# A change to a kernel

A Trainium2 kernel in raw Bass for eight cores. Each change is traced through the code before it is run; then its result is given, and at the end why.

## The inputs

From the reference program:

~~~python
kernel_name = 'mk_vit_tower_cls_d4_tok_img1024_r4_60f518'
~~~

The reference program's inputs, by name, type and shape, before any split over the cores:

~~~text
x: float32 [4, 5, 128, 128]
cls_tok: float32 [1, 1, 256]
L0_tok_W: float32 [320, 256]
L0_tok_gamma: float32 [256]
L0_attn_WQ: float32 [1024, 256]
L0_attn_bQ: float32 [1024]
L0_attn_WK: float32 [1024, 256]
L0_attn_bK: float32 [1024]
L0_attn_WV: float32 [1024, 256]
L0_attn_bV: float32 [1024]
L0_attn_WO: float32 [256, 1024]
L0_attn_bO: float32 [256]
L0_attn_Wg: float32 [1024, 256]
L0_attn_bg: float32 [1024]
L0_attn_alpha_logit: float32 [16, 64]
L0_attn_ln_gamma: float32 [256]
L0_attn_ln_beta: float32 [256]
L0_ffn_w1_shared: float32 [256, 1024]
L0_ffn_w2_shared: float32 [1024, 256]
L0_ffn_w1_routed: float32 [8, 256, 1024]
L0_ffn_w2_routed: float32 [8, 1024, 256]
L0_ffn_w_router: float32 [256, 8]
L1_attn_W_qkv: float32 [3072, 256]
L1_attn_b_qkv: float32 [3072]
L1_attn_W_o: float32 [256, 1024]
L1_attn_b_o: float32 [256]
L1_ffn_Wg: float32 [16, 256]
L1_ffn_W1: float32 [16, 256, 256]
L1_ffn_b1: float32 [16, 256]
L1_ffn_W2: float32 [16, 256, 256]
L1_ffn_b2: float32 [16, 256]
L1_ffn_W3: float32 [16, 256, 256]
L1_ffn_b3: float32 [16, 256]
L2_attn_Wq: float32 [256, 256]
L2_attn_Wk: float32 [256, 256]
L2_attn_Wv: float32 [256, 256]
L2_ffn_classifier_weight: float32 [40, 256]
L2_ffn_e_score_correction_bias: float32 [40]
L2_ffn_gate_up_proj: float32 [40, 256, 256]
L2_ffn_down_proj: float32 [32, 256, 128]
L3_attn_W_in: float32 [256, 1024]
L3_attn_W_delta: float32 [512, 512]
L3_attn_b_delta: float32 [512]
L3_attn_W_B: float32 [512, 16]
L3_attn_W_C: float32 [512, 16]
L3_attn_A_log: float32 [512, 16]
L3_attn_D_param: float32 [512]
L3_attn_W_out: float32 [512, 256]
L3_ffn_gate_w: float32 [8, 256]
L3_ffn_gate_b: float32 [8]
L3_ffn_w1: float32 [8, 1024, 256]
L3_ffn_b1: float32 [8, 1024]
L3_ffn_w2: float32 [8, 256, 1024]
L3_ffn_b2: float32 [8, 256]
~~~

## The kernel

This version passes the check below. Parts that the changes do not touch are left out, as marked.

~~~python
from contextlib import ExitStack
import numpy as np
import concourse.bass as bass
from concourse import mybir
P = 128
D = 256
C = D // P
CORES = 8
B = 4
N = 257
T = N + 1
OWN = 130
PRE = N - OWN
PF = 320
EPS = 1e-5
# ... lines 16 to 18 left out
SCW = SC0 + SC1
EMIN, EMAX = -8, 128
NEXP = EMAX - EMIN + 1
# ... lines 22 to 24 left out
HP = 8
A0_W = 4 * C * P + D + 4 + P
A1_W = 3 * C * P + D + 3 + P
A2_W = QUADS * 2 * C * P
DI, NS, KT = 512, 16, 4
class Ffn:
    def __init__(self, name, units, mt, gated, experts, rows, top, width, ahead, lag, up_load, dn_load):
# ... lines 32 to 37 left out
        self.up_w, self.dn_w = mats * C * mt * P, mt * D
# ... lines 39 to 46 left out
FFNS = [Ffn("f0", 9, 8, False, 8, 9, 2, T, 1, 0, 1, 1), Ffn("f1", 16, 2, True, 16, 16, 4, T, 3, 6, 2, 4),
        Ffn("f2", 32, 1, True, 40, 33, 6, T, 5, 11, 4, 8), Ffn("f3", 8, 8, False, 8, 8, 1, OWN, 1, 0, 1, 1)]
def columns(*parts):
    at, table = 0, {}
    for n, w in parts:
# ... lines 52 to 62 stand in the diff
LOADS += [("a3_in", 0, 2048), ("a3_delta", 0, 2048), ("a3_bcout", 0, 128 + 1024)] + FFNS[3].loads()
PLACE = {(what, which): k for k, (what, which, _) in enumerate(LOADS)}
WR_AT, WR_W = {}, 0
for _f in FFNS:
    WR_AT[_f.name] = WR_W
# ... lines 68 to 70 left out
def build(nc, dram, out):
# ... lines 72 to 78 left out
    with ctx:
        def sb(name, shape, dtype=f32):
            return ctx.enter_context(nc.sbuf_tensor(name, shape, dtype))
        sems = {}
        def sem(name):
            if name not in sems:
                assert len(sems) < 157, sorted(sems)
                sems[name] = ctx.enter_context(nc.semaphore(name))
            return sems[name]
        HT = sb("HT", [P, C, T])
        HO = sb("HO", [P, C, OWN])
        XN = sb("XN", [P, C, T])
        XN2 = sb("XN2", [P, C, T])
        XC = sb("XC", [P, C, T])
        SQ = sb("SQ", [P, C, T])
# ... lines 94 to 99 stand in the diff
        route_vals, route_repl = (sb(f"route_{x}", [P, TILES, EXPERTS + 8]) for x in ("vals", "repl"))
        route_top8, route_red = sb("route_top8", [P, TILES, 8]), sb("route_red", [P, 4, TILES])
        route_grp, route_grpr = (sb(f"route_{x}", [P, TILES, 10]) for x in ("grp", "grpr"))
        cwt = sb("cwt", [P, T])
        ring = sb("ring", [P, RING, RING_W])
        region = (nc.sbuf_base + 31) // 32 * 32
        class Arena:
            def __init__(self, at):
                self.at = at
            def take(self, name, *shape, dtype=f32, rows=P):
                t = nc.alloc_sbuf_tensor_at(name, [P] + list(shape), dtype, offset=region + 4 * self.at)
                self.at += (int(np.prod(shape)) + 7) // 8 * 8
                assert region + 4 * self.at <= nc.sbuf_usable_end, (name, self.at)
                return t[tuple([slice(0, rows)] + [slice(None)] * len(shape))]
        ps = ctx.enter_context(nc.psum_tensor("ps", [P, 8, BANK], f32))
        def const(name):
            a, b = CONSTS[name]
            return consts[:, a:b]
# ... lines 118 to 124 stand in the diff
            return row.unsqueeze(1).broadcast_to([row.shape[0], n, row.shape[1]])
        def raw(what, which=0):
            k = PLACE[what, which]
            return ring[:, k % RING, 0:LOADS[k][2]]
        def loaded(eng, what, which=0):
            k = PLACE[what, which]
# ... lines 131 to 137 stand in the diff
            count = high_count = 0
            def __init__(self, src, dst, ready, w=T, scale=1.0, eps=0, gamma=None, hi=None):
                self.src, self.dst, self.ready, self.parts = src, dst, ready, list(enumerate(parts(w)))
                self.scale, self.eps, self.gamma, self.hi = scale, eps, gamma, hi
                self.n, self.first_high = Norm.count + 1, Norm.high_count + 1
                Norm.count += len(self.parts)
                Norm.high_count += len(self.parts) * (hi is not None)
            def done(self, i=-1):
                return sem("ln_out"), self.n + i % len(self.parts)
            def high(self):
                return sem("ln_hi"), self.first_high + len(self.parts) - 1
            def pe(self, pe):
                pe.wait_ge(*self.ready)
                for i, c in self.parts:
                    for k in range(C):
                        mm = pe.matmul(ps[:, i, 0:c.stop - c.start], mean_mat, self.src[:, k, c], start=(k == 0), stop=(k == C - 1))
                    mm.then_inc(sem("ln_mean"), 1)
                keep_clock(pe, 2)
                for i, c in self.parts:
                    pe.wait_ge(sem("ln_sq"), self.n + i)
                    for k in range(C):
# ... lines 159 to 168 stand in the diff
                    act.activation(SQ[:, 0, c], ps[:, 2 + i, 0:c.stop - c.start], ACT.Ln, bias=epsc[:, self.eps:self.eps + 1], scale=self.scale).then_inc(sem("ln_log"), 1)
                for i, c in self.parts:
                    act.wait_ge(sem("ln_log"), self.n + i)
                    act.activation(SQ[:, 1, c], SQ[:, 0, c], ACT.Exp, scale=-0.5).then_inc(sem("ln_rstd"), 1)
            def scaled(self, dve, to, i, c):
                dve.wait_ge(sem("ln_rstd"), self.n + i)
                rstd = SQ[:, 1, c]
                if self.gamma is None:
                    return dve.tensor_tensor(to[:, :, c], XC[:, :, c], over(rstd, C), ALU.mult)
                for k in range(C):
                    ins = dve.scalar_tensor_tensor(to[:, k, c], XC[:, k, c], self.gamma[:, k:k + 1], rstd, ALU.mult, ALU.mult)
                return ins
            def dve(self, dve):
                for i, c in self.parts:
                    dve.wait_ge(sem("ln_mean"), self.n + i)
                    dve.tensor_tensor(XC[:, :, c], self.src[:, :, c], over(ps[:, i, 0:c.stop - c.start], C), ALU.subtract).then_inc(sem("ln_cent"), 1)
                if self.hi is not None:
                    for i, c in self.parts:
                        self.scaled(dve, self.hi, i, c).then_inc(sem("ln_hi"), 1)
                for i, c in self.parts:
                    self.scaled(dve, self.dst, i, c).then_inc(sem("ln_out"), 1)
        def ready_table(act, func):
            act.activation(epsc[:, 4:5], epsc[:, 0:1], func)
# ... lines 192 to 208 left out
                    mm = pe.matmul(out, w[0], x[1], start=False, stop=(k == len(pairs) - 1))
            return mm
        ar = Arena(floor)
        xt = ar.take("xt", 3, D)
        wtok = ar.take("wtok", 3, D)
# ... lines 214 to 225 stand in the diff
                for k in range(3):
# ... lines 227 to 233 stand in the diff
            dve.memset(epsc[:, 0:1], EPS).then_inc(sem("ln_eps"), 1)
# ... lines 235 to 244 stand in the diff
            dve.wait_ge(*tok_norm.done())
            cls_column(dve).then_inc(sem("h0"), 1)
        n0 = Norm(HT, XN, (sem("h0"), 1), scale=1.0 + EPS, eps=1, gamma=vec("ln_gamma"))
        ar = Arena(floor)
# ... lines 249 to 251 left out
        powt, powr = ar.take("powt", HP, NEXP), ar.take("powr", HP, NEXP)
        lga = ar.take("lga", 4, HP)
# ... lines 254 to 258 left out
        at0 = [ar.take(f"at0{i}", SCW) for i in range(2)]
        vt0 = [ar.take(f"vt0{i}", 2, P) for i in range(2)]
        og0 = ar.take("og0", N)
        rs0 = ar.take("rs0", 2, T)
        lastp, lastv, vl0 = ar.take("lastp", 2), ar.take("lastv", 1), ar.take("vl0", 2)
        E0 = -EMIN
        def R(e):
# ... lines 266 to 271 stand in the diff
                s = n % 2
                pe.wait_ge(sem("pair_wl"), n + 1)
                if n:
                    pe.wait_ge(sem("a0_vg"), n)
# ... lines 276 to 278 left out
                def feature_major(bank, i):
                    for k in range(C):
                        mm = split3(pe, ps[:, bank, 0:T], [x[:, (i * C + k) * P:(i * C + k + 1) * P] for x in w],
# ... lines 282 to 324 left out
            def mix(n):
                pe.wait_ge(sem("pair_vsb"), n + 1)
                if n == HP - 1:
                    keep_clock(pe, 10)
                pe.wait_ge(sem("pair_added"), n + 1)
                pe.matmul(ps[:, 3, 0:1], const("headones"), lastp[:, n % 2:n % 2 + 1], start=True, stop=True).then_inc(sem("a0_last"), 1)
                for h in range(2):
# ... lines 332 to 334 left out
                    mm = pe.matmul(o[:, P:N], v[:, 1, :], at0[h][:, SC0:SCW], start=False, stop=True)
                mm.then_inc(sem("pair_o"), 1)
            def output(n):
                if n == HP - 1:
                    keep_clock(pe, 4)
# ... lines 340 to 344 left out
            keep_clock(pe, 5, bank=6)
            scores(0)
            project(1)
            for n in range(HP):
                mix(n)
                if n + 1 < HP:
                    scores(n + 1)
                output(n)
# ... lines 353 to 380 stand in the diff
            def split(n):
                loaded(act, "a0", n)
                if n >= 2:
                    act.wait_ge(sem("a0_proj"), 2 * n - 2)
# ... lines 385 to 392 stand in the diff
                act.wait_ge(*n0.done(i))
                for k in range(C):
                    ins = act.activation(xs[0][:, k, c], XN[:, k, c], ACT.Identity, bias=vec("ln_beta")[:, k:k + 1])
                ins.then_inc(sem("pair_xh"), 1)
# ... lines 397 to 403 stand in the diff
                act.activation(q0[n % 2], ps[:, 0, 0:N], ACT.Identity, bias=w[:, 1280:1281]).then_inc(sem("a0_q"), 1)
                act.activation(k0[n % 2], ps[:, 1, 0:N], ACT.Identity, bias=w[:, 1281:1282]).then_inc(sem("pair_qk"), 1)
                act.wait_ge(sem("a0_proj"), 2 * n + 2)
                act.activation(g0[n % 2], ps[:, 2, 0:N], ACT.Silu, bias=w[:, 1283:1284]).then_inc(sem("a0_vg"), 1)
# ... lines 408 to 411 left out
            ready_table(act, ACT.Ln)
        def a0_dve(dve):
# ... lines 414 to 417 left out
            n0.dve(dve)
            for i, c in n0.parts:
                dve.wait_ge(*n0.done(i))
                for k in range(C):
                    ins = dve.tensor_scalar(XN2[:, k, c], XN[:, k, c], vec("ln_beta")[:, k:k + 1], None, ALU.add)
                ins.then_inc(sem("a0_xn"), 1)
            for i, c in n0.parts:
                dve.wait_ge(sem("a0_xn"), i + 1)
                dve.wait_ge(sem("pair_xh"), i + 1)
# ... lines 427 to 440 stand in the diff
                bq, bk = (raw("a0", n)[:, 1280 + x:1281 + x] for x in range(2))
                def view(bank, w):
                    return ps[:, bank, 0:2 * P].rearrange("p (a b) -> p a b", b=w)
                def powered(to, x, bias, power):
                    return dve.scalar_tensor_tensor(to, x, bias, power, ALU.add, ALU.mult)
                dve.wait_ge(sem("a0_pow"), n + 1)
                dve.wait_ge(sem("a0_q"), n + 1)
                powered(q16, view(0, 16), bq, over(up[:, E0 - 8:E0 + 8], 16))
                powered(q32, view(0, 64)[:, :, 32:64], bq, over(up[:, E0:E0 + 32], 4))
                dve.wait_ge(sem("pair_qk"), n + 1)
                powered(kB, view(1, 32), bk, over(down[:, R(24):R(24) + 32], 8))
                powered(kA, view(1, 32)[:, :, 0:16], bk, over(down[:, R(8):R(8) + 16], 8))
                dve.tensor_tensor(lastp[:, n % 2:n % 2 + 1], q[:, N - 1:N], k[:, N - 1:N], ALU.mult)
                powered(k32, view(1, 64)[:, :, 0:32], bk, over(down[:, R(32):R(32) + 32], 4)).then_inc(sem("a0_prep"), 1)
            def tokens(n):
# ... lines 456 to 458 left out
                dve.tensor_tensor(vt0[n % 2], ps[:, 7, 0:2 * P].rearrange("p (a b) -> p a b", b=P), over(w[:, 1284:1284 + P], 2), ALU.add)\
                    .then_inc(sem("pair_vsb"), 1)
            def mask(n):
                dve.wait_ge(sem("pair_s"), 2 * n + 2)
                for h in range(2):
                    dve.copy_predicated(at0[h], const("causal").bitcast(u32), ps[:, 4 + h, 0:SCW]).then_inc(sem("a0_at"), 1)
# ... lines 465 to 473 left out
            def add(n):
                dve.wait_ge(sem("pair_y"), n + 1)
                for d in range(C):
                    ins = dve.tensor_tensor(HT[:, d, 0:N], HT[:, d, 0:N], ps[:, 3 + 3 * d, 0:N], ALU.add)
# ... lines 478 to 483 stand in the diff
            for n in range(HP):
                gate(n)
                if n + 2 < HP:
                    split(n + 2)
# ... lines 488 to 495 left out
        def a0_pool(pool):
            for h in range(2):
                pool.memset(at0[h], 0.0).then_inc(sem("a0_zero"), 1)
            for n in range(HP):
                up, down = powt[:, n, :], powr[:, n, :]
                pool.wait_ge(sem("a0_pow"), n + 1)
                pool.wait_ge(sem("a0_q"), n + 1)
                q, k = q0[n % 2], k0[n % 2]
                pool.tensor_tensor(q64, q[:, 0:2 * P].rearrange("p (a b) -> p a b", b=P)[:, :, 64:P], over(up[:, E0:E0 + 64], 2), ALU.mult)
                pool.tensor_tensor(q128, q[:, P:N], up[:, E0:E0 + P + 1], ALU.mult)
                pool.wait_ge(sem("pair_qk"), n + 1)
                pool.tensor_tensor(k64, k[:, 0:2 * P].rearrange("p (a b) -> p a b", b=P)[:, :, 0:64], over(down[:, R(64):R(64) + 64], 2), ALU.mult)
                pool.tensor_tensor(k128, k[:, 0:2 * P].rearrange("p (a b) -> p a b", b=P), over(down[:, R(P):R(P) + P], 2), ALU.mult)\
                    .then_inc(sem("a0_prepg"), 1)
        h_a0 = (sem("pair_added"), HP + 1)
        class Layer:
            steps = preset = 0
            all = []
            def __init__(self, f, src, ready):
# ... lines 515 to 517 left out
                self.norm = Norm(src, XN, ready, w=f.width, hi=xs[0] if f.split else None)
# ... lines 519 to 529 left out
            def sem(self, n):
                return sem(f"ff_{n}")
            def total(self, n):
                f, p = self.f, self.p
                every, plain, split = f.units * f.groups, not f.gated, f.split
                return {"xs": len(parts(f.width)) * split, "wuhi": every * split, "wu": every * split, "wdhi": f.units * f.dn_parts * split, "wd": f.units * f.dn_parts * split,
# ... lines 536 to 542 left out
            def wait(self, eng, n, v):
                if v > 0:
                    eng.wait_ge(*self.at(n, v))
# ... lines 546 to 552 left out
            def logits_pe(self, pe):
# ... lines 554 to 556 left out
                for j, t0 in enumerate(self.tiles):
                    for k in range(C):
                        mm = pe.matmul(ps[:, f.route_bank, j * 40:j * 40 + f.experts], XN[:, k, t0:t0 + P], self.wr[:, k, :], start=(k == 0), stop=(k == C - 1))
                mm.then_inc(self.sem("logits"), 1)
            def turn(self, pe):
                self.wait(pe, "cw", 1)
                for j, t0 in enumerate(self.tiles):
                    mm = pe.transpose(ps[0:self.f.rows, self.f.route_bank + 1, t0:t0 + P], self.cw[:, j, 0:self.f.rows], ident)
# ... lines 565 to 572 left out
            def weight_row(self, eng, u):
                for i, (a, b, tile) in enumerate(self.chunks):
                    if a <= u < b:
                        self.wait(eng, f"rows{i}", 16)
                        return tile[:, u - a, :]
            def hidden(self, pe, u, g):
# ... lines 579 to 585 left out
                for i in range(2):
                    a, m = (i, g) if f.gated else (0, 2 * g + i)
                    for k in range(C):
                        col = ((a * C + k) * f.mt + m) * P
                        if not f.split:
                            mm = pe.matmul(self.bank(u * f.groups + g, i), raw("f3_up", u)[:, col:col + P], XN[:, k, 0:w], start=(k == 0), stop=(k == C - 1))
                            continue
                        mm = split3(pe, self.bank(u * f.groups + g, i), [x[:, col:col + P] for x in self.wu[u % self.slots]],
                                    [x[:, k, 0:w] for x in xs], k == 0, k == C - 1)
                return mm
            def first_hidden(self, pe):
                f, w = self.f, self.f.width
                jobs = []
                for i in range(2):
                    a, m = (i, 0) if f.gated else (0, i)
                    cols = [((a * C + k) * f.mt + m) * P for k in range(C)]
                    jobs.append((self.bank(0, i), [([x[:, c:c + P] for x in self.wu[0]], [x[:, k, 0:w] for x in xs]) for k, c in enumerate(cols)]))
                def low_ready():
                    self.logits_pe(pe)
                    self.wait(pe, "xs", len(parts(w)))
# ... lines 606 to 635 left out
            def tokens_dve(self, dve):
# ... lines 637 to 641 left out
                for i, c in enumerate(parts(w)):
                    dve.wait_ge(*self.norm.done(i))
                    dve.tensor_tensor(xs[1][:, :, c], XN[:, :, c], xs[0][:, :, c].bitcast(f32), ALU.subtract).then_inc(self.sem("xs"), 1)
# ... lines 645 to 678 left out
            def route_act(self, act):
                e = self.f.experts
                if self.p in ("f0", "f2"):
                    self.wait(act, "shifted", 1)
                    act.activation(self.prob[:, :, 0:e], self.lg[:, :, 0:e], ACT.Exp).then_inc(self.sem("prob"), 1)
                if self.p == "f1":
                    self.wait(act, "logits", 1)
                    act.activation(self.lg[:, :, 0:e], self.logits(), ACT.Exp, scale=-1.0).then_inc(self.sem("prob"), 1)
            def route_dve(self, dve):
# ... lines 688 to 690 left out
                scale = spread(red[:, 2, :], e)
# ... lines 692 to 699 left out
                if self.p == "f0":
                    yield from self.normaliser(dve, pr)
                    yield from st(dve, dve.tensor_tensor(value, pr, scale, ALU.mult))
# ... lines 703 to 705 left out
                    last = dve.tensor_tensor(x[:, :, 1:e + 1], x[:, :, 1:e + 1], scale, ALU.mult)
                if self.p == "f1":
# ... lines 708 to 718 left out
                    last = dve.scalar_tensor_tensor(x[:, :, 0:e], x[:, :, 0:e], 2.5, scale, ALU.mult, ALU.mult)
                if self.p == "f2":
                    yield from self.normaliser(dve, pr)
                    yield from st(dve, dve.tensor_tensor(pr, pr, scale, ALU.mult))
                    yield from st(dve, dve.tensor_tensor(value, pr, over(vec("score_b"), nt), ALU.add))
# ... lines 724 to 728 left out
                if self.p == "f3":
                    yield from st(dve, dve.tensor_tensor(value, logits, over(vec("gate_b"), nt), ALU.add))
                    yield from self.top(dve, 1, e, v, r)
                    last = dve.tensor_tensor(x[:, :, 0:e], chosen, value, ALU.not_equal)
# ... lines 733 to 737 left out
        class Gated(Layer):
# ... lines 739 to 752 left out
            def bank(self, G, i):
# ... lines 754 to 765 left out
            def pe(self, pe):
# ... lines 767 to 769 left out
                for s in self.steps_range():
                    o = s - f.lag - 3
                    for g in range(f.groups):
                        G = s * f.groups + g
# ... lines 774 to 781 left out
                keep_clock(pe, 4, bank=0)
            def output(self, pe, o):
# ... lines 784 to 788 left out
                if self.p == "f1" and o == 0:
                    for d in range(C):
                        pe.matmul(ps[:, 4 + d, 0:w], vec("f1_b2")[0:16, d * P:(d + 1) * P], self.cwt, start=True, stop=False)
                fresh, final = o == 0 and self.p != "f1", o == f.units - 1
                for d in range(C):
                    for m in range(f.mt):
                        mm = split3(pe, ps[:, 4 + d, 0:w], [x[:, m * D + d * P:m * D + (d + 1) * P] for x in self.wd[o % 4]],
                                    [x[:, m, :] for x in self.hid[o % 3]], fresh and m == 0, final and m == f.mt - 1)
                mm.then_inc(self.sem("out"), 1)
            def act(self, act):
                f, w = self.f, self.f.width
                self.norm.act(act)
                self.route_act(act)
                for s in self.steps_range():
                    v, l = s - f.lag, s - f.lag - 1
                    if s == f.units:
                        ready_table(act, ACT.Ln)
                    for g in range(f.groups):
                        if g == 0 and 0 <= l < f.units:
                            self.wait(act, "raws", l + 1)
                            self.wait(act, "out", l - 2)
                            act.copy(self.hid[l % 3][0], self.prod[l % len(self.prod)]).then_inc(self.sem("hi"), 1)
                        if s < f.units:
                            G = s * f.groups + g
                            self.wait(act, "hps", G + 1)
                            self.wait(act, "raw", G - 1)
                            bias = vec("f1_b1")[:, s * f.mt + g:s * f.mt + g + 1] if self.p == "f1" else 0.0
                            act.activation(self.sig[G % 2], self.bank(G, 0), ACT.Silu, bias=bias).then_inc(self.sem("sig"), 1)
                        if s + f.ahead < f.units:
                            self.high_up(act, s + f.ahead, g)
                        if (s, g) == self.out_at:
                            self.rows_out(act)
                        if (s, g) == self.in_at:
                            self.rows_in(act)
                        if g:
                            continue
                        if 0 <= v < f.units:
                            self.high_dn(act, v, 0)
            def dve(self, dve):
# ... lines 828 to 833 left out
                for s in self.steps_range():
                    v, l = s - f.lag, s - f.lag - 2
                    for g in range(f.groups):
# ... lines 837 to 843 left out
                        if s < f.units:
                            G = s * f.groups + g
                            self.wait(dve, "sig", G + 1)
                            self.wait(dve, "hid", s - len(self.prod) + 1)
                            x, q = self.bank(G, 1), self.prod[s % len(self.prod)][:, g, :]
                            if self.p == "f1":
                                ins = dve.scalar_tensor_tensor(q, x, vec("f1_b3")[:, s * f.mt + g:s * f.mt + g + 1], self.sig[G % 2], ALU.add, ALU.mult)
# ... lines 851 to 868 left out
                dve.tensor_tensor(HT[:, :, :], HT[:, :, :], ps[:, 4:6, 0:w], ALU.add).then_inc(self.sem("added"), 1)
            def pool(self, pool):
                f = self.f
                for v in range(f.units):
# ... lines 873 to 875 left out
                    pool.tensor_tensor(q, q, over(cwb, f.groups), ALU.mult).then_inc(self.sem("raws"), 1)
                    if self.p == "f2" and v == 24:
                        pool.tensor_tensor(XC[:, :, :], XN[:, :, :], over(self.weight_row(pool, f.units), C), ALU.mult).then_inc(self.sem("zero"), 1)
                        self.wait(pool, "zero", 1)
                        pool.tensor_tensor(HT[:, :, :], HT[:, :, :], XC[:, :, :], ALU.add).then_inc(self.sem("zero"), 1)
        class Plain(Layer):
            def place(self, ar):
# ... lines 883 to 891 left out
                if p == "f0":
                    self.chunks = [(0, 2, SQ[:, :, :]), (2, 4, XC[:, :, :]), (4, f.rows, ar.take(f"{p}rows", f.rows - 4, w))]
                else:
                    self.chunks = [(0, f.rows, ar.take(f"{p}rows", f.rows, w))]
            def bank(self, G, i):
# ... lines 897 to 907 left out
            def pe(self, pe):
# ... lines 909 to 911 left out
                def unit_hidden(u):
                    for g in range(f.groups):
                        G = u * f.groups + g
# ... lines 915 to 918 left out
                def outputs(u):
                    bank = self.out_bank(u)
# ... lines 921 to 925 left out
                    for d in range(C):
                        if u == 0 and d == 1:
                            self.turn(pe)
                        for m in range(f.mt):
                            col, first, last = m * D + d * P, m == 0, m == f.mt - 1
                            out = ps[:, bank + d, 0:w]
                            if d == 0 and m % 2 == 0:
                                G = u * f.groups + m // 2 + 1
# ... lines 934 to 950 left out
            def act(self, act):
                f, w = self.f, self.f.width
                self.norm.act(act)
                if f.split:
                    self.route_act(act)
                for u in range(f.units):
                    for g in range(f.groups):
                        G = u * f.groups + g
                        self.wait(act, "hps", G + 1)
                        if f.split:
                            self.wait(act, "hid", G - 2)
                            act.activation(self.raw[G % 3], self.bank_pair(G), ACT.Silu).then_inc(self.sem("sig"), 1)
                        else:
                            self.wait(act, "out", u - 1)
                            for i in range(2):
                                m = 2 * g + i
                                ins = act.activation(self.hid[u % 2][0][:, m, :], self.bank(G, i), ACT.Relu,
                                                     bias=vec("f3_b1")[:, u * f.mt + m:u * f.mt + m + 1])
                            ins.then_inc(self.sem("sig"), 1)
                        if f.split and u + 1 < f.units:
                            self.high_up(act, u + 1, g)
                        if f.split:
                            self.high_dn(act, u, g)
                        if (u, g) == (1, f.groups - 1):
                            self.rows_out(act)
                        if (u, g) == (2, 0):
                            self.rows_in(act)
                if f.split:
                    ready_table(act, ACT.Ln)
                    self.wait(act, "out", f.units - 1)
            def dve(self, dve):
# ... lines 982 to 987 left out
                def scale(u):
# ... lines 989 to 994 left out
                            ins = dve.scalar_tensor_tensor(o[:, d, :], x[:, d, :], vec("f3_b2")[:, u * C + d:u * C + d + 1], k, ALU.add, ALU.mult)
# ... lines 996 to 1002 left out
                for u in range(f.units):
# ... lines 1004 to 1007 left out
                    for g in range(f.groups):
                        G = u * f.groups + g
# ... lines 1010 to 1054 left out
        def a1_pe(pe):
# ... lines 1056 to 1085 left out
            def mix(n):
                pe.wait_ge(sem("pair_added"), HP + 1 + n + 1)
# ... lines 1088 to 1145 left out
        def a1_dve(dve):
# ... lines 1147 to 1157 left out
            dve.tensor_copy(hide_query, const("hide_query")).then_inc(sem("a1_hide"), 1)
            for c in range(C):
                h = HT[:, c, 0:N]
                dve.tensor_scalar(h, h, vec("bO1")[:, c:c + 1], None, ALU.add).then_inc(sem("a1_bias"), 1)
            dve.wait_ge(sem("a1_bias"), C)
            dve.sem_inc(sem("pair_added"), 1)
# ... lines 1164 to 1187 left out
            def add(n):
# ... lines 1189 to 1191 left out
                ins.then_inc(sem("pair_added"), 1)
# ... lines 1193 to 1209 left out
        h_a1 = (sem("pair_added"), HP + 1 + HP + 1)
# ... lines 1211 to 1229 left out
        def a2_pe(pe):
# ... lines 1231 to 1241 left out
            def project(j):
# ... lines 1243 to 1246 left out
                for i in range(2):
                    for k in range(C):
                        col = ((2 * j + i) * C + k) * P
# ... lines 1250 to 1328 left out
            for j in range(QUADS):
                for x in range(4):
# ... lines 1331 to 1334 left out
                    if x == 3 and j % 2:
                        if j == QUADS - 1:
                            keep_clock(pe, 4, bank=0)
                        final(j // 2)
            keep_clock(pe, 6, bank=0)
        def a2_act(act):
            n2.act(act)
            def projected(j):
                b = 4 + 2 * (j % 2)
                act.wait_ge(sem("a2_proj"), 2 * j + 1)
                act.activation(q2[j], ps[:, b, 0:N], ACT.Copy, scale=QS)
                act.wait_ge(sem("a2_proj"), 2 * j + 2)
                act.activation(k2[j], ps[:, b + 1, 0:N], ACT.Identity, bias=const("k_one")).then_inc(sem("a2_qk"), 1)
            def exps(u):
# ... lines 1349 to 1353 left out
                act.activation(pt2[j % 2][:, t, 2 * p:2 * p + 2, :], ps[:, b:b + 2, 0:N], ACT.Exp).then_inc(sem("a2_e"), 1)
# ... lines 1355 to 1366 left out
            act.activation(pl2, ps[0:HEADS, 7, 0:N], ACT.Exp).then_inc(sem("a2_el"), 1)
# ... lines 1368 to 1373 left out
        def a2_dve(dve):
            n2.dve(dve)
            def taken_values():
                dve.wait_ge(sem("a2_vps"), 1)
                dve.wait_ge(sem("a2_zero"), 4)
                for t in range(2):
                    dve.tensor_copy(vt2[:, t, :, 0:ONE], ps[:, 0, t * D:(t + 1) * D].rearrange("p (h x) -> p h x", x=16))
                own_head = ident[0:HEADS, 0:HEADS]
                dve.tensor_copy(vr2[:, :, ONE], own_head)
                dve.tensor_tensor(vr2[:, :, 0:ONE], ps[0:HEADS, 1, 0:D].rearrange("p (h x) -> p h x", x=16), spread(own_head, 16), ALU.mult).then_inc(sem("a2_vsb"), 1)
            def last_token(j):
                dve.wait_ge(sem("a2_qk"), j + 1)
                heads = const("block16")[:, j * HEADS:(j + 1) * HEADS]
# ... lines 1387 to 1391 left out
            def lowered(j):
                dve.wait_ge(sem("a2_ql"), j + 1)
                dve.wait_ge(sem("a2_ml"), 1)
                dve.scalar_tensor_tensor(q2[j][:, N - 1:N], const("k_one"), ml2[:, j:j + 1], q2[j][:, N - 1:N], ALU.mult, ALU.add)
                dve.wait_ge(sem("a2_t"), j + 1)
                dve.tensor_tensor(q2[j][:, 0:N - 1], q2[j][:, 0:N - 1], ps[:, 4 + j, 0:N - 1], ALU.add).then_inc(sem("a2_qm"), 1)
            def add(c):
# ... lines 1399 to 1403 left out
                dve.tensor_tensor(HT[:, c, 0:N], HT[:, c, 0:N], zo2, ALU.add).then_inc(sem("a2_taken"), 1)
# ... lines 1405 to 1433 left out
        f2 = Gated(FFNS[2], HT, h_a2)
        XP = XN2
        n3 = Norm(HT, XP, f2.done())
# ... lines 1437 to 1455 left out
        wo3 = raw("a3_bcout")[:, KT * 2 * NS:KT * 2 * NS + KT * D].rearrange("p (k d) -> p k d", d=D)
# ... lines 1457 to 1473 left out
        def a3_pe(pe):
# ... lines 1475 to 1504 left out
            def spread_c(j):
# ... lines 1506 to 1508 left out
                for i in range(2):
                    n = 2 * j + i
                    mm = pe.matmul(c_out(j)[:, i * OWN:(i + 1) * OWN], ident[:, n:n + 1].broadcast_to([P, P]), ct3, start=True, stop=True)
                mm.then_inc(sem("a3_cps"), 1)
            def turn_du(ct):
                pe.wait_ge(sem("a3_du"), ct + 1)
                for t in range(2):
                    mm = pe.transpose(dt_out[:, t * P:(t + 1) * P], du3[:, ct, 1 + t * P:1 + (t + 1) * P], ident)
# ... lines 1517 to 1533 left out
            def total(q):
# ... lines 1535 to 1539 left out
                for i in range(rows):
                    mm = pe.matmul(y_out(ct), ident, hb3[q % HB][:, i, kept], start=(j == 0 and i == 0), stop=(j == PAIRS - 1 and i == rows - 1))
# ... lines 1542 to 1574 left out
            keep_clock(pe, 4, bank=7)
            for d in range(C):
                output(KT - 1, d)
        def a3_act(act):
            n3.act(act)
            act.activation(a3e, vec("A_log"), ACT.Exp).then_inc(sem("a3_ae"), 1)
# ... lines 1581 to 1586 left out
            ready_table(act, ACT.Exp)
            def softplus(m):
                e, b = ab3[:, m, :], vec("b_delta")[:, m:m + 1]
# ... lines 1590 to 1594 left out
                act.activation(e, e, ACT.Exp, scale=-1.0).then_inc(sem("a3_sp"), 1)
                act.wait_ge(sem("a3_sp"), 2 * m + 1)
                act.activation(e, e, ACT.Ln, bias=1.0).then_inc(sem("a3_sp"), 1)
            def decays(q):
# ... lines 1599 to 1602 left out
                for i in range(2):
                    col = ct * NS + 2 * j + i
                    e = act.activation(dA3[q % DA][:, i, :], d3[:, ct, 1:N], ACT.Exp, scale=a3c[:, col:col + 1])
# ... lines 1606 to 1628 left out
        def a3_dve(dve):
            n3.dve(dve)
            dve.wait_ge(*n3.done())
            dve.tensor_copy(XN[:, :, 0:OWN], XP[:, :, 0:OWN]).then_inc(sem("a3_xp"), 1)
            first = const("first").bitcast(u32).rearrange("p (c t) -> p c t", t=OWN)
            dve.wait_ge(sem("a3_xp"), 1)
            dve.copy_predicated(XP[:, :, own], first, XN[:, :, 0:OWN]).then_inc(sem("a3_xp"), 1)
            dve.tensor_copy(HO[:, :, :], HT[:, :, own]).then_inc(sem("a3_ho"), 1)
            dve.wait_ge(sem("a3_ho"), 1)
            dve.copy_predicated(HO[:, :, :], first, HT[:, :, 0:OWN]).then_inc(sem("a3_ho"), 1)
# ... lines 1639 to 1649 left out
            def diagonals(j):
                n = slice(2 * j, 2 * j + 2)
                dve.scalar_tensor_tensor(dg3[:, 0, n, :], over(ident, 2), const("late"), spread(bt_out[0][:, n], P), ALU.mult, ALU.mult).then_inc(sem("a3_dg_low"), 1)
                dve.tensor_tensor(dg3[:, 1, n, :], over(ident, 2), spread(bt_out[1][:, n], P), ALU.mult).then_inc(sem("a3_dg_low"), 1)
# ... lines 1654 to 1665 left out
            def finish(ct):
# ... lines 1667 to 1669 left out
                dve.scalar_tensor_tensor(y, u3[:, ct, own], vec("D_param")[:, ct:ct + 1], y_out(ct), ALU.mult, ALU.add).then_inc(sem("a3_yd"), 1)
# ... lines 1671 to 1673 left out
            dve.tensor_scalar(d3[:, 0, :], delta_out, vec("b_delta")[:, 0:1], 0.0, ALU.add, ALU.max).then_inc(sem("a3_pre"), 1)
# ... lines 1675 to 1678 left out
            dve.tensor_scalar(bt3[:, 0, :], bt_out[0], const("late"), None, ALU.mult).then_inc(sem("a3_bt"), 1)
            dve.tensor_copy(bt3[:, 1, :], bt_out[1]).then_inc(sem("a3_bt"), 1)
            diagonals(0)
            dve.tensor_scalar(b03, b0_out, const("carry"), None, ALU.mult).then_inc(sem("a3_b0"), 1)
# ... lines 1683 to 1703 left out
        def a3_pool(pool):
            def diagonals(j):
                n = slice(2 * j, 2 * j + 2)
                for t in range(2):
                    pool.tensor_tensor(dg3[:, t, n, :], over(ident, 2), spread(bt3[:, t, n], P), ALU.mult).then_inc(sem("a3_dg_high"), 1)
# ... lines 1709 to 1738 left out
        def source(k):
            what, u, _ = LOADS[k]
            return dram["w_" + what][u]
        block = ctx.enter_context(nc.Block())
        @block.sync
# ... lines 1744 to 1749 stand in the diff
            sp.wait_ge(*f3.done())
            sp.dma_start(out.rearrange("(c p) t -> p c t", p=P), HO[:, :, :]).then_inc(sem("stored"), 16)
            sp.wait_ge(sem("stored"), 16)
        @block.tensor
        def _(pe):
            tok_pe(pe)
            tok_norm.pe(pe)
# ... lines 1757 to 1759 left out
            f1.pe(pe)
            a2_pe(pe)
            f2.pe(pe)
            a3_pe(pe)
            f3.pe(pe)
# ... lines 1765 to 1771 stand in the diff
            f1.act(act)
            a2_act(act)
            f2.act(act)
            a3_act(act)
            f3.act(act)
        @block.vector
        def _(dve):
            tok_dve(dve)
            tok_norm.dve(dve)
# ... lines 1781 to 1798 left out
def constants(core):
    out = np.zeros((P, CONST_W), np.float32)
    r = np.arange(P)
    def put(name, v):
# ... lines 1803 to 1812 stand in the diff
    token = np.concatenate([r, r])[None]
    put("hide_key", token > step)
    put("hide_query", np.where(token <= step, -BIG, 0.0))
    un = np.zeros((P, 2, 64))
# ... lines 1817 to 1820 left out
    put("unpad", un.reshape(P, -1))
    put("k_one", r[:, None] % 32 == 16)
    put("block16", np.concatenate([H4 * j + r[:, None] // 32 == np.arange(16)[None] for j in range(QUADS)], 1))
    put("first", 1.0 - core % 2)
    put("carry", core % 2)
    put("late", np.where(r[:, None] + 1 < PRE, core % 2, 1))
    return out
def by_part(a):
    a = np.asarray(a)
    return np.ascontiguousarray(a.reshape((-1, P) + a.shape[1:]).swapaxes(0, 1))
def pack(*parts):
    return np.concatenate([np.asarray(p, np.float32).reshape(P, -1) for p in parts], 1)
def in_loads(n, units):
    return np.stack([pack(*units[k:k + n]) for k in range(0, len(units), n)])
def layouts(i):
    i = {k: np.asarray(v) for k, v in i.items()}
    a = {}
    x = i["x"].reshape(B, 5, 16, 8, 16, 8).transpose(0, 2, 4, 1, 3, 5).reshape(B, D, PF)
    patches = [by_part(np.concatenate([x[b].T, np.zeros((3 * P - PF, D), np.float32)])) for b in range(B)]
    a["wtok"] = by_part(np.concatenate([i["L0_tok_W"], np.zeros((3 * P - PF, D), np.float32)]))
    def col(v):
        return by_part(v.reshape(-1))
    b2 = np.zeros((P, D), np.float32)
    b2[0:16] = i["L1_ffn_b2"]
    a["vecs"] = pack(col(i["cls_tok"]), col(i["L0_tok_gamma"]), col(i["L0_attn_ln_gamma"]), col(i["L0_attn_ln_beta"]),
# ... lines 1846 to 1852 stand in the diff
        pairs.append(pack(*[by_part(i["L0_attn_W" + n][rows].T) for n in ("Q", "K", "g", "V")],
                          i["L0_attn_WO"][:, rows].T, *[col(i["L0_attn_b" + n][rows]) for n in ("Q", "K", "V", "g")],
                          np.repeat(i["L0_attn_bV"][None, rows], P, 0)))
    a["w_a0"] = np.stack(pairs)
    w, bq = i["L1_attn_W_qkv"].reshape(1024, 3, D), i["L1_attn_b_qkv"].reshape(1024, 3)
    pairs = []
    for m in range(HP):
        rows = slice(m * P, (m + 1) * P)
        pairs.append(pack(*[by_part(w[rows, n].T) for n in range(3)], i["L1_attn_W_o"][:, rows].T,
                          *[col(bq[rows, n]) for n in range(3)], np.repeat(bq[None, rows, 2], P, 0)))
    a["w_a1"] = np.stack(pairs)
    quads = []
    for m in range(QUADS):
        for n in "qk":
            wt = np.zeros((D, 4, 32), np.float32)
            wt[:, :, 0:16] = i["L2_attn_W" + n][64 * m:64 * m + 64].T.reshape(D, 4, 16)
            quads.append(by_part(wt.reshape(D, P)))
    a["w_a2"] = pack(*quads)[None]
    a["w_a2v"] = pack(by_part(i["L2_attn_Wv"].T))[None]
    a["w_f0_up"] = np.stack([pack(by_part(m)) for m in [i["L0_ffn_w1_shared"], *i["L0_ffn_w1_routed"]]])
    a["w_f0_dn"] = np.stack([pack(by_part(m)) for m in [i["L0_ffn_w2_shared"], *i["L0_ffn_w2_routed"]]])
# ... lines 1874 to 1878 left out
    a["w_f3_up"] = np.stack([pack(by_part(i["L3_ffn_w1"][e].T)) for e in range(8)])
    a["w_f3_dn"] = np.stack([pack(by_part(i["L3_ffn_w2"][e].T)) for e in range(8)])
    a["wr"] = np.concatenate([by_part(m) for m in (i["L0_ffn_w_router"], i["L1_ffn_Wg"].T, i["L2_ffn_classifier_weight"].T, i["L3_ffn_gate_w"].T)], 2)
    a["w_a3_in"] = pack(by_part(i["L3_attn_W_in"]))[None]
    a["w_a3_delta"] = pack(by_part(i["L3_attn_W_delta"]))[None]
    a["w_a3_bcout"] = pack(by_part(np.concatenate([i["L3_attn_W_B"], i["L3_attn_W_C"]], 1)), by_part(i["L3_attn_W_out"]))[None]
    return a, patches
def kernel(**inputs):
# ... lines 1887 to 1890 left out
    for core in range(CORES):
        arrays = dict(shared, xt=patches[core // 2], consts=constants(core))
        maps.append({f"in_{n}": v for n, v in arrays.items()})
    dram = {n[3:]: nc.dram_tensor(n, v.shape, mybir.dt.float32, kind="ExternalInput").ap() for n, v in maps[0].items()}
    out = nc.dram_tensor("out_0", (D, OWN), mybir.dt.float32, kind="ExternalOutput").ap()
    build(nc, dram, out)
    r = run_bass_kernel_spmd(nc, maps, core_ids=list(range(CORES)))
    halves = [np.asarray(r.results[core]["out_0"]).T for core in range(CORES)]
    return np.stack([np.concatenate([halves[2 * b], halves[2 * b + 1][2 * OWN - N:]]) for b in range(B)])
~~~

## The check

Each version is built for the chip and then run in the instruction-level simulator with its race detector on. The run must end, and the outputs must be finite and agree with the reference within bounds. A version can fail by a data race, a semaphore race, a deadlock, NaN or inf, wrong values, a read of memory that it has not written, or a refusal by the build. The simulator fills memory that was never written with NaN and refuses most reads of bytes that still belong to an earlier tile.

## Change 1, to the kernel above

~~~diff
--- before.py
+++ after.py
@@ -52,11 +52,12 @@
         table[n] = (at, at + w)
         at += w
     return table, at
-CONSTS, CONST_W = columns(("ident", P), ("mean", P), ("headones", P), ("expo", NEXP), ("expo_r", NEXP), ("causal", SCW),
+CONSTS, CONST_W = columns(("ident", P), ("headones", P), ("causal", SCW),
                           ("hide_key", 2 * P), ("hide_query", 2 * P), ("unpad", 2 * 64), ("block16", QUADS * 16), ("k_one", 1), ("first", C * OWN), ("carry", 1), ("late", 1))
 VECS, VEC_W = columns(("cls", C), ("tok_gamma", C), ("ln_gamma", C), ("ln_beta", C), ("bO0", C), ("bO1", C), ("alpha", 8),
                       ("b_delta", 4), ("A_log", 64), ("D_param", 4), ("gate_b", 8), ("score_b", 40),
-                      ("f1_b1", 32), ("f1_b3", 32), ("f1_b2", D), ("f3_b1", 64), ("f3_b2", 16))
+                      ("f1_b1", 32), ("f1_b3", 32), ("f1_b2", D), ("f3_b1", 64), ("f3_b2", 16),
+                        ("expo", NEXP), ("expo_r", NEXP))
 LOADS = [("a0", n, A0_W) for n in range(HP)] + FFNS[0].loads()
 LOADS += [("a1", n, A1_W) for n in range(HP)] + FFNS[1].loads()
 LOADS += [("a2v", 0, C * D), ("a2", 0, A2_W)] + FFNS[2].loads()
@@ -94,6 +95,7 @@
         consts = sb("consts", [P, CONST_W])
         vecs = sb("vecs", [P, VEC_W])
         epsc = sb("epsc", [P, 5])
+        mean_sb = sb("mean_sb", [P, P])
         wr_all = sb("wr_all", [P, C, WR_W])
         TILES, EXPERTS = 3, 40
         route_lg, route_prob, route_cw = (sb(f"route_{x}", [P, TILES, EXPERTS + 1]) for x in ("lg", "prob", "cw"))
@@ -118,7 +120,7 @@
         def vec(name):
             a, b = VECS[name]
             return vecs[:, a:b]
-        ident, mean_mat = const("ident"), const("mean")
+        ident, mean_mat = const("ident"), mean_sb[:, :]
         def spread(col, w):
             return col.unsqueeze(2).broadcast_to([col.shape[0], col.shape[1], w])
         def over(row, n):
@@ -131,7 +133,7 @@
             eng.wait_ge(sem(f"ring{k % RING}"), 16 * (k // RING + 1))
         def parts(w):
             return [slice(0, w // 2), slice(w // 2, w)] if w > OWN else [slice(0, w)]
-        def keep_clock(pe, n, x=ident, bank=7):
+        def keep_clock(pe, n, x=mean_mat, bank=7):
             for _ in range(n):
                 pe.matmul(ps[:, bank, 0:P], x, x, start=True, stop=True)
         class Norm:
@@ -159,10 +161,12 @@
                         mm = pe.matmul(ps[:, 2 + i, 0:c.stop - c.start], mean_mat, SQ[:, k, c], start=(k == 0), stop=(k == C - 1))
                     mm.then_inc(sem("ln_var"), 1)
                 keep_clock(pe, 6)
-            def act(self, act):
+            def act(self, act, between=None):
                 for i, c in self.parts:
                     act.wait_ge(sem("ln_cent"), self.n + i)
                     act.activation(SQ[:, :, c], XC[:, :, c], ACT.Square).then_inc(sem("ln_sq"), 1)
+                if between:
+                    between()
                 act.wait_ge(sem("ln_eps"), 4)
                 for i, c in self.parts:
                     act.wait_ge(sem("ln_var"), self.n + i)
@@ -214,12 +218,13 @@
         def tok_load(eng):
             eng.dma_start(xt, dram["xt"]).then_inc(sem("tok_x"), 16)
             eng.dma_start(wtok, dram["wtok"]).then_inc(sem("tok_w"), 16)
+            eng.dma_start(vecs[:, :], dram["vecs"]).then_inc(sem("vecs_in"), 16)
+        def const_load(eng):
             eng.dma_start(consts[:, :], dram["consts"]).then_inc(sem("const_in"), 16)
-            eng.dma_start(vecs[:, :], dram["vecs"]).then_inc(sem("vecs_in"), 16)
             eng.dma_start(wr_all[:, :, :], dram["wr"]).then_inc(sem("wr_in"), 16)
         def tok_pe(pe):
             pe.wait_ge(sem("tok_zero"), 1)
-            keep_clock(pe, 9, XC[:, 0, 0:P])
+            keep_clock(pe, 9)
             pe.wait_ge(sem("tok_x"), 16)
             pe.wait_ge(sem("tok_w"), 16)
             for d in range(C):
@@ -227,7 +232,6 @@
                     r = min(P, PF - k * P)
                     mm = pe.matmul(ps[:, 2 + d, 0:D], wtok[0:r, k, d * P:(d + 1) * P], xt[0:r, k, :], start=(k == 0), stop=(k == 2))
             mm.then_inc(sem("tok_ps"), 1)
-            pe.wait_ge(sem("const_in"), 16)
         def cls_column(dve):
             return dve.tensor_copy(HT[:, :, 0], vec("cls"))
         def tok_dve(dve):
@@ -235,10 +239,12 @@
             dve.memset(epsc[:, 1:2], EPS * EPS).then_inc(sem("ln_eps"), 1)
             dve.memset(epsc[:, 2:3], EPS * RMS_EPS).then_inc(sem("ln_eps"), 1)
             dve.memset(epsc[:, 3:4], 1.0).then_inc(sem("ln_eps"), 1)
+            dve.memset(mean_mat, 1.0 / D).then_inc(sem("tok_zero"), 1)
+            dve.memset(HT[:, :, 0:1], 0.0).then_inc(sem("tok_h"), 1)
             dve.memset(HT[:, :, N:T], 0.0).then_inc(sem("tok_h"), 1)
-            dve.memset(XC[:, 0, 0:P], 0.0).then_inc(sem("tok_zero"), 1)
-            dve.wait_ge(sem("vecs_in"), 16)
-            cls_column(dve).then_inc(sem("tok_h"), 1)
+            dve.memset(ps[:, 4:6, 0:SCW], 0.0).then_inc(sem("pair_added"), 1)
+            dve.wait_ge(sem("tok_ps"), 1)
+            dve.tensor_copy(HT[:, :, 1:N], ps[:, 2:4, 0:D]).then_inc(sem("tok_h"), 1)
             decay_dve(dve)
         tok_norm = Norm(HT, HT, (sem("tok_h"), 3), gamma=vec("tok_gamma"))
         def tok_cls(dve):
@@ -266,6 +272,7 @@
             return EMAX - e
         def a0_pe(pe):
             n0.pe(pe)
+            pe.wait_ge(sem("const_in"), 16)
             keep_clock(pe, 3)
             pe.wait_ge(sem("pair_xh"), 2)
             def project(n):
@@ -353,28 +360,27 @@
                 if n + 2 < HP:
                     project(n + 2)
         def decay_act(act):
+            act.wait_ge(sem("ln_eps"), 4)
+            ready_table(act, ACT.Ln)
             act.wait_ge(sem("a0_lg"), 2)
             act.activation(lga[:, 1, :], lga[:, 0, :], ACT.Exp).then_inc(sem("a0_lga"), 1)
             act.wait_ge(sem("a0_lga"), 1)
             act.activation(lga[:, 2, :], lga[:, 1, :], ACT.Ln, bias=1.0).then_inc(sem("a0_lga"), 1)
+        def first_powers(act):
             act.wait_ge(sem("a0_lg"), 4)
-            act.wait_ge(sem("const_in"), 16)
-            powers(act, range(2))
+            powers(act, range(1))
         def powers(act, pairs):
             for m in pairs:
-                act.activation(powt[:, m, :], const("expo"), ACT.Exp, scale=lga[:, 3, m:m + 1])
-                act.activation(powr[:, m, :], const("expo_r"), ACT.Exp, scale=lga[:, 3, m:m + 1]).then_inc(sem("a0_pow"), 1)
+                act.activation(powt[:, m, :], vec("expo"), ACT.Exp, scale=lga[:, 3, m:m + 1])
+                act.activation(powr[:, m, :], vec("expo_r"), ACT.Exp, scale=lga[:, 3, m:m + 1]).then_inc(sem("a0_pow"), 1)
         def decay_dve(dve):
             dve.tensor_scalar(lga[:, 0, :], vec("alpha"), -1.0, None, ALU.mult).then_inc(sem("a0_lg"), 1)
             dve.wait_ge(sem("a0_lg"), 1)
             dve.tensor_tensor(lga[:, 0, :], lga[:, 0, :], vec("alpha"), ALU.min).then_inc(sem("a0_lg"), 1)
             dve.tensor_scalar(lga[:, 3, :], vec("alpha"), 0.0, None, ALU.min).then_inc(sem("a0_lg"), 1)
-            dve.wait_ge(sem("tok_ps"), 1)
-            dve.tensor_copy(HT[:, :, 1:N], ps[:, 2:4, 0:D]).then_inc(sem("tok_h"), 1)
             dve.wait_ge(sem("a0_lga"), 2)
             dve.wait_ge(sem("a0_lg"), 3)
             dve.tensor_tensor(lga[:, 3, :], lga[:, 3, :], lga[:, 2, :], ALU.subtract).then_inc(sem("a0_lg"), 1)
-            dve.memset(ps[:, 4:6, 0:SCW], 0.0).then_inc(sem("pair_added"), 1)
         def copies_dve(dve):
             dve.wait_ge(sem("const_in"), 16)
         def a0_act(act):
@@ -385,8 +391,8 @@
                 act.copy(wh[n % 2], raw("a0", n)[:, 0:3 * C * P]).then_inc(sem("pair_wh"), 1)
             split(0)
             split(1)
-            powers(act, range(2, 4))
-            n0.act(act)
+            powers(act, range(1, 2))
+            n0.act(act, lambda: powers(act, range(2, 3)))
             for i, c in n0.parts:
                 act.activation(rs0[:, 0, c], ps[:, 2 + i, 0:c.stop - c.start], ACT.Ln, bias=epsc[:, 0:1]).then_inc(sem("a0_log"), 1)
             for i, c in n0.parts:
@@ -397,7 +403,7 @@
             for i, c in n0.parts:
                 act.wait_ge(sem("a0_log"), i + 1)
                 act.activation(rs0[:, 1, c], rs0[:, 0, c], ACT.Exp, scale=-0.5).then_inc(sem("a0_rstd"), 1)
-            powers(act, range(4, HP))
+            powers(act, range(3, HP))
             for n in range(HP):
                 w = raw("a0", n)
                 act.wait_ge(sem("a0_proj"), 2 * n + 1)
@@ -427,14 +433,14 @@
                 dve.tensor_tensor(xs[1][:, :, c], XN2[:, :, c], xs[0][:, :, c].bitcast(f32), ALU.subtract).then_inc(sem("pair_xl"), 1)
             split(1)
             copies_dve(dve)
-            for i, c in n0.parts:
-                dve.wait_ge(sem("a0_rstd"), i + 1)
-                dve.tensor_tensor(XN[:, :, c], XC[:, :, c], over(rs0[:, 1, c], C), ALU.mult).then_inc(sem("a0_xr"), 1)
-            dve.wait_ge(sem("a0_xr"), 2)
-            for c in range(C):
-                dve.scalar_tensor_tensor(HT[:, c, 0:N], XN[:, c, 0:N], vec("bO0")[:, c:c + 1], HT[:, c, 0:N], ALU.add, ALU.add).then_inc(sem("a0_res"), 1)
-            dve.wait_ge(sem("a0_zero"), 2)
-            dve.wait_ge(sem("a0_res"), C)
+            def residual():
+                for i, c in n0.parts:
+                    dve.wait_ge(sem("a0_rstd"), i + 1)
+                    dve.tensor_tensor(XN[:, :, c], XC[:, :, c], over(rs0[:, 1, c], C), ALU.mult).then_inc(sem("a0_xr"), 1)
+                dve.wait_ge(sem("a0_xr"), 2)
+                for c in range(C):
+                    dve.scalar_tensor_tensor(HT[:, c, 0:N], XN[:, c, 0:N], vec("bO0")[:, c:c + 1], HT[:, c, 0:N], ALU.add, ALU.add).then_inc(sem("a0_res"), 1)
+                dve.wait_ge(sem("a0_res"), C)
             def prep(n):
                 up, down = powt[:, n, :], powr[:, n, :]
                 q, k = q0[n % 2], k0[n % 2]
@@ -478,6 +484,8 @@
                 ins.then_inc(sem("pair_added"), 1)
             prep(0)
             tokens(0)
+            residual()
+            dve.wait_ge(sem("a0_zero"), 2)
             mask(0)
             prep(1)
             tokens(1)
@@ -1744,6 +1752,8 @@
         def _(sp):
             tok_load(sp)
             for k, (_, _, words) in enumerate(LOADS):
+                if k == 2:
+                    const_load(sp)
                 if k >= RING:
                     sp.wait_ge(*freed(k - RING))
                 sp.dma_start(ring[:, k % RING, 0:words], source(k)).then_inc(sem(f"ring{k % RING}"), 16)
@@ -1765,7 +1775,7 @@
         @block.scalar
         def _(act):
             decay_act(act)
-            tok_norm.act(act)
+            tok_norm.act(act, lambda: first_powers(act))
             a0_act(act)
             f0.act(act)
             a1_act(act)
@@ -1803,10 +1813,7 @@
         a, b = CONSTS[name]
         out[:, a:b] = v
     put("ident", np.eye(P))
-    put("mean", 1.0 / D)
     put("headones", r[:, None] // 64 == r[None, :] // 64)
-    put("expo", np.arange(EMIN, EMAX + 1)[None])
-    put("expo_r", np.arange(EMAX, EMIN - 1, -1)[None])
     seen = np.concatenate([np.arange(N)[None] >= r[:, None], np.arange(P, N)[None] >= r[:, None] + P], 1)
     put("causal", seen)
     step = np.concatenate([np.broadcast_to(r % 64 + 64 * x, (P, P)).T for x in range(2)], 1)
@@ -1846,7 +1853,8 @@
                      col(i["L0_attn_bO"]), col(i["L1_attn_b_o"]), col(i["L0_attn_alpha_logit"]), col(i["L3_attn_b_delta"]),
                      by_part(i["L3_attn_A_log"]), col(i["L3_attn_D_param"]),
                      np.repeat(i["L3_ffn_gate_b"][None], P, 0), np.repeat(i["L2_ffn_e_score_correction_bias"][None], P, 0),
-                     col(i["L1_ffn_b1"]), col(i["L1_ffn_b3"]), b2, col(i["L3_ffn_b1"]), col(i["L3_ffn_b2"]))
+                     col(i["L1_ffn_b1"]), col(i["L1_ffn_b3"]), b2, col(i["L3_ffn_b1"]), col(i["L3_ffn_b2"]),
+                     *[np.repeat(x[None], P, 0) for x in (np.arange(EMIN, EMAX + 1), np.arange(EMAX, EMIN - 1, -1))])
     pairs = []
     for m in range(HP):
         rows = slice(m * P, (m + 1) * P)
~~~

### Trace

1. The hunks, in order.
- CONSTS loses "mean", "expo" and "expo_r"; VECS gains "expo" and "expo_r".
- New buffer `mean_sb` [P, P]; `mean_mat` now names it; `keep_clock` defaults to `mean_mat`, bank 7.
- `Norm.act` takes a `between` callback, run after the squares.
- `tok_load` now loads xt, wtok, vecs; a new `const_load` loads consts and wr.
- `tok_pe`: `keep_clock(pe, 9)` uses the new default, and the `const_in` wait leaves its end.
- `tok_dve`: memsets of `mean_mat`, HT column 0 and PSUM banks 4 and 5; the `vecs_in` wait and the first `cls_column` go; `tok_ps` wait and HT copy move in.
- `a0_pe`: `const_in` wait after `n0.pe(pe)`.
- `decay_act`, `first_powers`, `powers`, `decay_dve`: regrouped; tables read from `vec`.
- `a0_act`: powers split 1 / 2 / 3..7.
- `a0_dve`: the residual becomes `residual()`, called after `tokens(0)`.
- SP issues `const_load` at k == 2; the scalar block passes `first_powers`; host arrays follow.

2. Space and layout. CONSTS drops 128 + 2 × 137 = 402 words per partition, VECS gains 274, `mean_sb` 128. The net is 0 words, apart from padding. NEXP = 128 + 8 + 1 = 137, and the host appends `np.arange(EMIN, EMAX + 1)` then the reversed one, each 137 wide, repeated over P rows, in the order of the VECS names. No width mismatch.

3. Who writes `mean_mat` before PE reads it? `dve.memset(mean_mat, 1.0 / D).then_inc(sem("tok_zero"), 1)` is the only printed increment of `tok_zero`, and PE opens with `pe.wait_ge(sem("tok_zero"), 1)`. PE therefore sees it written for `keep_clock` and for both norms. 1/256 equals the old constant's value. This closes on that wait.

4. `tok_h` must reach 3 for `tok_norm`. The increments are the HT[:, :, 0:1] memset, the HT[:, :, N:T] memset and the HT[:, :, 1:N] copy: three, covering columns 0, 257 and 1..256. Column 0 is 0 instead of cls during the token norm; a normalised zero column is finite (eps is added) and is overwritten by `cls_column` after `tok_norm.done()`. Values of other columns do not depend on it, since the mean is over features.

5. PSUM in the opening. The memset covers banks 4 and 5; PE at that time uses bank 7 (clock) and 2, 3 (tokens). The copy from banks 2 and 3 waits `tok_ps` 1. PE's next writes there are the variance matmuls of `tok_norm`, which wait `ln_sq`, itself behind `ln_cent` and so behind the DVE after that copy. Banks are not shared at one time.

6. Vecs. The DMA is `eng.dma_start(vecs[:, :], dram["vecs"]).then_inc(sem("vecs_in"), 16)`. Which wait now stands before the first read? DVE order after the change is: four epsc memsets, `mean_mat` memset, two HT memsets, PSUM memset, `dve.wait_ge(sem("tok_ps"), 1)`, the HT copy, then `decay_dve`, whose first line is `dve.tensor_scalar(lga[:, 0, :], vec("alpha"), -1.0, ...)`. The line `dve.wait_ge(sem("vecs_in"), 16)` was removed and not re-added in `tok_dve` or `decay_dve`, both of which are printed in full.

7. Could `tok_ps` stand in for it? PE increments `tok_ps` after waits on `tok_x` 16 and `tok_w` 16. Vecs is the third DMA on the SP queue, issued after both, so neither semaphore says anything about it. The Trainium skill's DMA page states that completion is not FIFO per issuing engine, and that only a DMA's full completion increment shows its data has landed; here the order is not even the helpful one. `tok_zero` and `ln_eps` come from DVE itself. No path leads from the vecs DMA to the read of alpha.

8. Does ACT supply the order? `decay_act` waits `ln_eps` 4, then `a0_lg` 2, which DVE raises only after reading alpha. `first_powers` waits `a0_lg` 4 and reads `vec("expo")`; formerly `const_in` guarded the table. Now ACT's chain also goes back only to DVE. Likewise `tok_norm.scaled` reads `vec("tok_gamma")`, and `cls_column` reads `vec("cls")`, with only engine semaphores ahead. The unordered access thus spreads over several reads.

9. In time, would vecs have landed? It holds about 814 words per partition, roughly 417 KB. PE meanwhile runs six fp32 matmuls after `tok_w`, then DVE copies 512 columns. The bytes may well be there in the simulated timing, so NaN is not certain, but nothing orders the write and the read on any schedule.

10. Deadlock between ACT and DVE? `decay_act` passes `ln_eps` 4 and `a0_lg` 2, raises `a0_lga` 2; DVE passes and raises `a0_lg` 4, then enters `tok_norm.dve`. ACT squares, runs `first_powers` with `a0_lg` 4 met, and continues. No cycle. `a0_pow` still counts pairs in order 0, 1, 2, 3..7.

11. Consts. PE waits `const_in` before `a0` work, and DVE waits it in `copies_dve` before `causal`. SP issues `const_load` at k == 2, before any `freed` wait, so no new cycle starts there. The new `keep_clock` default needs no consts in the token phase.

12. The moved residual. `residual()` reads XC and rs0 and writes XN after `tokens(0)`. ACT's reads of XN raise `pair_xh`, for which DVE waited to i + 1 = 2 earlier. `a0_rstd` is raised before the ACT unit loop, so DVE does not block. HT gets the residual before `add(0)`, with `a0_res` = C waited inside. This closes.

13. Weighing. The counts, banks and moved residual hold. The read of `vec("alpha")` by DVE while the vecs DMA has no wait ahead of it is present on every schedule, and the race detector should report it first. A read of unwritten vecs is possible only if the DMA is slower than the token matmuls. The forecast is a failure by data race on `vecs`.

Verdict before the run: it fails with a data race (chance of passing: 4 in 100).

### Result

The version failed with a data race.

~~~text
RaceCondition: Single-core race (core 0)
READ(vecs) without proper synchronization with prior op WRITE(vecs) that updates vecs_in to 16, but this READ only waited on vecs_in >= 0. The prior op is SDMA packets on HWDGE queue of SP (qSPDynamicHW) engines 0,1,2,3,4,5,6,7,8,9,10,11,12,13,14,15 (#2 on engine 0).
Prior Instruction I-251 :  SP DMACopy out=[dt.float32@vecs_set:[[814, 128], [1, 814]]] in=[dt.float32@in_vecs_set:[[814, 128], [1, 814]]] queue=qSPDynamicHW mode=Copy oob_is_err=True cce_op=AluOpType.bypass single_packet=False ant_dge_precooked=True  update:S[vecs_in]+=16
Current Instruction I-6805 : DVE TensorScalarPtr out=[dt.float32@lga_53_set:[[32, 128], [1, 8]]] in=[dt.float32@vecs_set+12:[[814, 128], [1, 8]], -1] op0=AluOpType.mult reverse0=False op1=AluOpType.bypass reverse1=False apply_transpose=False is_tensor_scalar_addr=False is_scalar_tensor_tensor=False is_tensor_tensor_scan=False negate_second_output=False  update:S[a0_lg]++1
~~~

## Trying a fix

Step 6 found it: I-6805 is decay_dve's first read of vec("alpha"), offset 12 bytes in vecs, and I-251 is the vecs DMA. The READ waited on vecs_in >= 0; it needs 16. A wait opening decay_dve also orders the later readers named in step 8.

~~~diff
--- before.py
+++ after.py
@@ -375,4 +375,5 @@
                 act.activation(powr[:, m, :], vec("expo_r"), ACT.Exp, scale=lga[:, 3, m:m + 1]).then_inc(sem("a0_pow"), 1)
         def decay_dve(dve):
+            dve.wait_ge(sem("vecs_in"), 16)
             dve.tensor_scalar(lga[:, 0, :], vec("alpha"), -1.0, None, ALU.mult).then_inc(sem("a0_lg"), 1)
             dve.wait_ge(sem("a0_lg"), 1)
~~~

DVE now waits for the full count before alpha, tok_gamma and cls; ACT reaches expo and expo_r only behind a0_lg 4, so the wait covers it too. SP issues the vecs DMA without waiting on any engine, so no cycle arises, and no count or space changes. The remaining risk is a second fault behind the first, for instance an overlap in left-out lines with the moved residual or the earlier PSUM memset. Chance of passing: 88 in 100.

The patched version passed the check.

The pass confirms the cure: the restored wait orders the vecs DMA before alpha, and the second fault that the forecast feared did not show; the patched version was not run on a chip. The try says "offset 12 bytes", but 12 counts float32 elements: six parts of 2 precede alpha, so it lies 48 bytes in. The wait stands after the HT copy, so no printed part of the change is given up.

## Why change 1 failed

The rule is on the Trainium skill's DMA page: only a DMA's full completion increment shows that its data has landed. Before the change, the `vecs_in` wait in `tok_dve` stood ahead of `cls_column` and `decay_dve`, and so protected the later DVE reads of `vecs` and the reads ordered behind DVE's semaphores. A chip has no ordering here either: `tok_ps` vouches only for two DMAs issued before the vecs DMA, so stale alpha could be read. Whether the bytes would be late there was not run.

The trace in hindsight. Steps 6 and 7 decided it, and both hold: the deleted wait, then the proof that `tok_ps` cannot replace it. Recounted: CONSTS loses 128 + 2 × 137 = 402 words, VECS gains 274, `mean_sb` takes 128; VECS sums to 814 words, and 814 × 4 × 128 = 416,768 bytes, the "roughly 417 KB" of step 9. `tok_h` gets its three increments and `a0_lg` its four. The patched version keeps everything else, so its pass in the simulator supports steps 3 to 5 and 10 to 12, and covers the reads of step 8 (`expo`, `tok_gamma`, `cls`) behind the one restored wait. The unwritten read that step 9 left open did not come up: the run stopped at the race.

To carry over. When loads are regrouped and the first use of a loaded buffer, or the wait before it, is deleted or moved, check that a wait on that DMA's own semaphore still precedes the new first read, on the reading engine or through a chain of semaphores from another engine; a semaphore fed by earlier DMAs on the same queue does not cover it.
